# A change to a kernel

A Trainium2 kernel in raw Bass. Each change is traced through the code before it is run; then its result is given, and at the end why.

## The inputs

The reference program's inputs, by name, type and shape:

~~~text
L0_attn_hidden_states: float32 [4, 1024, 128]
L0_attn_Wq: float32 [128, 128]
L0_attn_bq: float32 [128]
L0_attn_Wk: float32 [8, 128]
L0_attn_Wv: float32 [8, 128]
L0_attn_bv: float32 [8]
L0_attn_Wo: float32 [128, 128]
L0_attn_bo: float32 [128]
L0_ffn_w_gate: int32 [384, 128]
L0_ffn_w_up: int32 [384, 128]
L0_ffn_w_down: int32 [128, 384]
L1_attn_Wq: float32 [128, 128]
L1_attn_bq: float32 [128]
L1_attn_Wk: float32 [128, 128]
L1_attn_bk: float32 [128]
L1_attn_Wv: float32 [128, 128]
L1_attn_bv: float32 [128]
L1_attn_Wo: float32 [128, 128]
L1_attn_bo: float32 [128]
L1_attn_beta: float32 [1]
L1_ffn_w_gate: int32 [384, 128]
L1_ffn_w_up: int32 [384, 128]
L1_ffn_w_down: int32 [128, 384]
~~~

## The kernel

This version passes the check below. Parts that the changes do not touch are left out, as marked.

~~~python
import numpy as np
import concourse.bass as bass
from concourse import mybir
from contextlib import ExitStack
F32 = mybir.dt.float32
BF16 = mybir.dt.bfloat16
I32 = mybir.dt.int32
ACT = mybir.ActivationFunctionType
ALU = mybir.AluOpType
AX = mybir.AxisListType
ds = bass.ds
B, T, D = 4, 1024, 128
P = 128
H0, HD = 16, 8
HID = 384
BLK = HID // P
NT = B * T // P
TPC = 4
CH = TPC * P
NC = B * T // CH
EPS = 1e-5
W_SCALE = float(np.float32(1.0 / 127.0))
Q_SCALE = HD ** -0.5
HG = 2
HPG = H0 // HG
PAIRS = B * HG
UNITS = 2 * PAIRS
KT = T // P
GROUPS = KT * 2
A_STEPS = TPC * HPG
AHEAD = 12
PROWS = 6 * HD
UP = 64
MROWS = 2
ARENA = 44 * CH
W_Q0, W_O0, W_Q1, W_K1, W_V1, W_O1, W_KV0 = range(7)
W_GATE, W_UP, W_DOWN = (7, 16), (10, 19), (13, 22)
NW = 25
def build(nc, x_in, Wq0, bq0, Wk0, Wv0, bv0, Wo0, bo0, wg0, wu0, wd0,
          Wq1, bq1, Wk1, bk1, Wv1, bv1, Wo1, bo1, beta1, wg1, wu1, wd1, out):
    ctx = ExitStack()
    with ctx:
        def sb(name, shape, dt=F32):
            return ctx.enter_context(nc.sbuf_tensor(name, shape, dt))
        def sem(name):
            return ctx.enter_context(nc.semaphore(name))
        q_near = nc.dram_tensor("q_near", [HD, 2, UNITS, HPG, CH], BF16, kind="Internal").ap()
        q_far = nc.dram_tensor("q_far", [HD, 2, UNITS, HPG, CH], BF16, kind="Internal").ap()
        k_near = nc.dram_tensor("k_near", [PAIRS, HD, 2, 2 * T], BF16, kind="Internal").ap()
        k_far = nc.dram_tensor("k_far", [PAIRS, HD, 2 * T], BF16, kind="Internal").ap()
        c_scr = nc.dram_tensor("c_scr", [PAIRS, 2, P, CH], F32, kind="Internal").ap()
        r_scr = nc.dram_tensor("r_scr", [PAIRS, 2, 4, 2, CH], F32, kind="Internal").ap()
        n_scr = nc.dram_tensor("n_scr", [PAIRS, P // HG, T], F32, kind="Internal").ap()
# ... lines 54 to 57 left out
        c_rd = c_scr.rearrange("i u (g r) t -> i u g r t", r=32)
        xres = sb("xres", [P, NT, D])
        xnT = sb("xnT", [P, B * T])
        wT = sb("wT", [P, NW, D])
        ident = sb("ident", [P, P])
        pair = sb("pair", [P, P])
        nmr = sb("nmr", [P, 2 * TPC])
        ones_row = sb("ones_row", [MROWS, T], BF16)
        bo_b = sb("bo_b", [P, 2, D])
        cols = sb("cols", [P, 24])
        bq0c, kvbc, bq1c, bk1c, bv1c = (cols[:, n:n + 1] for n in range(5))
        bq1s, bk1s, be = (cols[:, n:n + 1] for n in range(5, 8))
        q_bias, k_bias = cols[:, 8:9], cols[:, 9:10]
# ... lines 71 to 91 left out
        arena = sb("arena", [P, ARENA])
        def carve(buffer, at):
            at = [at]
            def part(words):
                at[0] += words
                assert at[0] <= buffer.shape[-1], (at, buffer.shape)
                return buffer[:, at[0] - words:at[0]]
            return part
# ... lines 100 to 117 left out
        def two(n=1):
            return part(2 * n * CH).rearrange("p (s n t) -> p s n t", s=2, n=n)[:, :, 0 if n == 1 else slice(0, n), :]
        hid1, silu1, up1 = two(BLK), two(), two()
        (s_q, s_qn, s_k, s_kn, kv, kvn, c_kv, c_kvn, c_k, c_kn, p1, p2, p3, p4, attn) = (
            two() for _ in range(15))
        result = two().rearrange("p s (n d) -> p s n d", d=D)
        cn = qa[:].rearrange("p s h t -> p (s h t)").bitcast(F32)[:, 0:T]
        xn1 = qa[:].rearrange("p s h t -> p (s h t)").bitcast(F32)[:, T:2 * T].rearrange("p (n d) -> p n d", d=D)
        x1 = part(T).rearrange("p (n d) -> p n d", d=D)
        bt = 2 * TPC
        stats1, mv1 = stats[:, 0:bt, :], mv[:, 0:bt, :]
        ps = ctx.enter_context(nc.psum_tensor("ps", [P, 8, CH], F32))
        ident_ready = sem("ident_ready")
        consts_ready = sem("consts_ready")
        x_loaded = [sem(f"x_loaded{n}") for n in range(NC)]
        w_loaded = sem("w_loaded")
        wi_loaded = sem("wi_loaded")
        small_loaded = sem("small_loaded")
# ... lines 136 to 179 left out
        ctx_n_ready = sem("ctx_n_ready")
# ... lines 181 to 194 left out
        xnT1_ready = sem("xnT1_ready")
        x1_biased = sem("x1_biased")
        qk1_done = sem("qk1_done")
        v1_done = sem("v1_done")
# ... lines 199 to 203 left out
        den_step = sem("den_step")
        den_done = sem("den_done")
        num_step = sem("num_step")
        rden_ready = sem("rden_ready")
        attn_ready = sem("attn_ready")
        out_stored = [sem(f"out_stored{n}") for n in range(2)]
        block = ctx.enter_context(nc.Block())
        def wait(eng, s, count):
            if not isinstance(count, int) or count > 0:
                eng.wait_ge(s, count)
        def address(eng, *aps):
            for ap in aps:
                if not isinstance(ap.offset, int):
                    eng.compute_val(ap.offset * mybir.dt.size(ap.dtype))
        def pairs(body):
            for i in range(PAIRS):
                body(i)
        def batches(body):
            for b in range(B):
                body(b)
        def is_first(b):
            return isinstance(b, int) and b == 0
        def is_last(b):
            return isinstance(b, int) and b == B - 1
        def is_last_pair(i):
            return isinstance(i, int) and i == PAIRS - 1
        def gu_bank(layer, at):
            return 4 + at % GU_BANKS[layer]
        def b_bank(g, k):
            return 4 + (4 * g + k) % 3
        def weigh(eng, op, tc, total, other, runs, s, n):
            for dst, q, run in ((total, s_q, runs[0]), (other, s_qn, runs[1])):
                op(dst[:, tc, :], q[:, tc, :], run[:, tc, :], ALU.mult).then_inc(s, 1)
            eng.wait_ge(s, n + 2)
            op(total[:, tc, :], total[:, tc, :], other[:, tc, :], ALU.add).then_inc(s, 1)
        def split_max(eng, ops, u):
            par = u % 2
            src, parts = nm_turned[:, par, :], nm_parts[:, par, :, :]
            eng.wait_ge(negmax_turned, u + 1)
            wait(eng, m_in[par], 16 * M_LOADS * (u // 2))
            ops.tensor_copy(parts[:, 0, :], src).then_inc(nm_step, 1)
            eng.wait_ge(nm_step, MROWS * u + 1)
            ops.tensor_tensor(parts[:, 1, :], src, parts[:, 0, :], ALU.subtract).then_inc(nm_step, 1)
# ... lines 247 to 269 left out
            def store_k(b, g, stored):
                rows = k_parts[32 * b:32 * b + HD, :, :]
                near = rows[:, 1:3, :].rearrange("p n t -> p (n t)").unsqueeze(1).broadcast_to([HD, 2, 2 * T])
                sp.dma_start(k_near[HG * b + g, :, :, :], near).then_inc(stored, 16)
                sp.dma_start(k_far[HG * b + g, :, :], rows[:, 0:2, :].rearrange("p n t -> p (n t)")).then_inc(stored, 16)
            def store_q(c, g):
                b, tc = divmod(c, 2)
                rows = slice(HPG * HD * g, HPG * HD * (g + 1))
                sp.wait_ge(q_step, 4 * c + 4)
                u = 2 * (HG * b + g) + tc
                for scr, j, m in ((q_near, 0, 0), (q_near, 1, 1), (q_far, 0, 0), (q_far, 1, 2)):
                    dst = scr[:, j, u, :, :].rearrange("d h t -> h d t")
                    sp.dma_start(dst, q_parts[rows, tc, m, :]).then_inc(q_stored[tc][g], 16)
            def stacks(q_dst, k_dst, low, i, par):
                qn = qn_rd[:, ds(2 * i + par, 1), :].broadcast_to([2 * HD, 2, HPG * CH])
                qf = qf_rd[:, ds(2 * i + par, 1), :].squeeze(1)
                kn = kn_rd[ds(i, 1)].squeeze(0)
                kf = kf_rd[ds(i, 1)].squeeze(0)
                address(sp, qn, qf, kn, kf)
                near, far = slice(low, low + 4 * HD), slice(low + 4 * HD, low + PROWS)
                return [(q_dst[near, par, :, :].rearrange("p h t -> p (h t)"), qn),
                        (q_dst[far, par, :, :].rearrange("p h t -> p (h t)"), qf),
                        (k_dst[near, par, :], kn), (k_dst[far, par, :], kf)]
            def load_a(i, par):
                u = 2 * i + par
                moves = stacks(qa, ka, UP, i, par)
                wait(sp, a_scores, A_STEPS * (u - 1))
                for dst, src in moves:
                    sp.dma_start(dst, src).then_inc(a_in[par], 16)
            def load_b(i, par):
                u = 2 * i + par
                moves = stacks(qb, kb, 0, i, par)
                moves.append((v_st[:, par, :, :, :].rearrange("p k s c -> p (k s c)"),
                              v_all[:, ds(i, 1), :, :, :].rearrange("p i k s c -> p (i k s c)")))
                wait(sp, pv_done, GROUPS * (u - 1))
                for dst, src in moves:
                    sp.dma_start(dst, src).then_inc(b_in[par], 16)
            def load_m(i, par):
                u = 2 * i + par
                sp.wait_ge(nm_step, MROWS * (u + 1))
                for p in range(MROWS):
                    for blk in range(MBLK):
                        dst = qb[PROWS + p:PROWS + p + 1, par, :, :].rearrange("p h (n b c) -> p (h n) b c", b=MBLK, c=32)
                        sp.dma_start(dst[:, :, blk, :],
                                     nm_parts[32 * blk:32 * blk + 32, par, p, :]).then_inc(m_in[par], 16)
            def store_ctx(i, par):
                dst = c_scr[ds(i, 1), par, :, :].squeeze(0)
                address(sp, dst)
                sp.wait_ge(ctx_taken, 2 * i + par + 1)
                sp.dma_start(dst, ctx_raw[:, par, :]).then_inc(ctx_stored[par], 16)
            def load_sums(p):
                src = c_scr[ds(p, 1), :, :, :]
                src = bass.AP(tensor=c_scr.tensor, offset=src.offset + 16 * CH,
                              ap=[[32 * CH, 8], [64, 16], [1, 64]])
                address(sp, src)
                for n in range(2):
                    sp.wait_ge(ctx_stored[n], 16 * (p + 1))
                sp.dma_start(sums[:, :], src).then_inc(sums_in, 16)
            def store_rsum(p):
                dst = r_scr[ds(p, 1)].squeeze(0).rearrange("u g s (a t) -> (u g s a) t", t=64)
                address(sp, dst)
                sp.wait_ge(rsum_ready, p + 1)
                sp.dma_start(dst, rsum[:, :]).then_inc(rsum_stored, 16)
            def load_ctx(p):
                moves = []
                for par in range(2):
                    for s in range(2):
                        rows = slice(32 * s, 32 * s + 32)
                        moves.append((ctx_in[rows, par, :], c_rd[ds(p, 1), par, :, 8 * s:8 * s + 8, :].squeeze(0)))
                        moves.append((rec_in[rows, par, :], r_scr[ds(p, 1), par, :, s, :].squeeze(0).unsqueeze(1)
                                      .broadcast_to([4, HD, CH])))
                address(sp, *(src for _, src in moves))
                sp.wait_ge(rsum_stored, 16 * (p + 1))
                for dst, src in moves:
                    sp.dma_start(dst, src).then_inc(ctx_loaded, 16)
            def store_ctx_n(p):
                dst = n_scr[ds(p, 1)].squeeze(0)
                address(sp, dst)
                sp.wait_ge(ctx_n_ready, p + 1)
                sp.dma_start(dst, ctx_n.rearrange("p u t -> p (u t)")).then_inc(ctx_n_stored, 16)
# ... lines 350 to 380 left out
            def load_cn(b):
                src = n_scr[ds(2 * b, 2)].rearrange("i r t -> (i r) t")
                if b == 0:
                    sp.wait_ge(a_scores, A_STEPS * UNITS)
                sp.wait_ge(ctx_n_stored, 16 * min(2 * b + 2, PAIRS))
                wait(sp, proj_done, 2 * b)
                sp.dma_start(cn, src).then_inc(cn_loaded, 16)
# ... lines 388 to 414 left out
            def store(b, tc):
                dst = out[ds(b, 1), tc * CH:(tc + 1) * CH, :].squeeze(0).rearrange("(n p) d -> p n d", p=P)
                address(sp, dst)
                sp.wait_ge(x_added[1], 2 * b + tc + 1)
                sp.dma_start(dst, result[:, tc, :, :]).then_inc(out_stored[tc], 16)
# ... lines 420 to 433 left out
        def add_y0(pool, c):
            pool.wait_ge(y_taken, c + 1)
            pool.wait_ge(x_biased, c + 1)
            tiles = xres[:, TPC * c:TPC * (c + 1), :]
            nc.gpsimd.tensor_tensor(tiles, tiles, y_sb[:, c % 2, :].rearrange("p (n d) -> p n d", d=D),
                                    ALU.add).then_inc(x_added[0], 1)
        @block.gpsimd
        def _(pool):
# ... lines 442 to 445 left out
            nc.gpsimd.memset(ones_row[:, :], 1.0).then_inc(consts_ready, 1)
            nc.gpsimd.memset(pair[:, :], 0.0).then_inc(consts_ready, 1)
            pool.wait_ge(wz_ready, 1)
            def col(v):
                return v.rearrange("(d a) -> d a", a=1)
# ... lines 451 to 462 left out
            pool.dma_start(bo_b[:, 1, :], bo1.partition_broadcast(P)).then_inc(small_loaded, 16)
            nc.gpsimd.memset(v_all[:, :, :, :, :], 0.0).then_inc(v_ones, 1)
            pool.wait_ge(v_ones, 1)
            for s in range(2):
                nc.gpsimd.memset(v_all[:, :, :, s, 16 + s:17 + s], 1.0).then_inc(v_ones, 1)
            pool.wait_ge(small_loaded, 16 * 15)
            pool.wait_ge(consts_ready, 2)
            own = ident[:, :].rearrange("p (h e) -> p h e", e=2)
            both = pair[:, :].rearrange("p (h e) -> p h e", e=2)
            for e in range(2):
                nc.gpsimd.tensor_tensor(both[:, :, e], own[:, :, 0], own[:, :, 1], ALU.add).then_inc(pair_ready, 1)
            def bias_x(c):
                pool.wait_ge(xn_ready, TPC * (c + 1))
                tiles = xres[:, TPC * c:TPC * (c + 1), :]
                nc.gpsimd.tensor_tensor(tiles, tiles, bo_b[:, 0, :].unsqueeze(1).broadcast_to([P, TPC, D]),
                                        ALU.add).then_inc(x_biased, 1)
            def hidden(layer, c, tc, act_g, up, hid, blocks=range(BLK)):
                wait(pool, y_done[layer], c - 1)
                for k in blocks:
                    n = BLK * c + k
                    slot = (BLK * tc + k) % 2
                    pool.wait_ge(gu_taken[layer], 2 * n + 2)
                    nc.gpsimd.tensor_tensor(hid[:, tc, k, :], act_g[:, slot, :], up[:, slot, :],
                                            ALU.mult).then_inc(h_ready[layer], 1)
            for c in range(NC):
                split = c if c > 1 else None
# ... lines 489 to 497 left out
            add_y0(pool, NC - 1)
            def normalise(p):
                pool.wait_ge(ctx_loaded, 128 * (p + 1))
                wait(pool, ctx_n_stored, 16 * p)
                nc.gpsimd.tensor_tensor(ctx_n, ctx_in, rec_in, ALU.mult).then_inc(ctx_n_ready, 1)
            for p in range(PAIRS):
                split_max(pool, nc.gpsimd, 2 * p + 1)
                if p:
                    normalise(p - 1)
                if p < PAIRS - 1:
                    split_max(pool, nc.gpsimd, 2 * p + 2)
            def combine(b, tc):
                c = 2 * b + tc
                pool.wait_ge(scans, 3 * c + 1)
                if not (is_last(b) and tc == 1):
                    wait(pool, den_done, c - 1)
                    nc.gpsimd.tensor_tensor(p3[:, tc, :], s_q[:, tc, :], c_k[:, tc, :],
                                            ALU.mult).then_inc(den_step, 1)
                pool.wait_ge(scans, 3 * c + 3)
                wait(pool, attn_ready, c - 1)
                weigh(pool, nc.gpsimd.tensor_tensor, tc, p1, p2, (c_kv, c_kvn), num_step, 3 * c)
            def bias_x1(b):
                pool.wait_ge(proj_added, 2 * b + 2)
                for n in range(2):
                    nc.gpsimd.tensor_tensor(xres[:, ds(bt * b + TPC * n, TPC), :], x1[:, TPC * n:TPC * n + TPC, :],
                                            bo_b[:, 1, :].unsqueeze(1).broadcast_to([P, TPC, D]),
                                            ALU.add).then_inc(x1_biased, 1)
            def mix(b):
                if b == 0:
                    bias_x1(0)
                for tc in range(2):
                    hidden(1, 2 * b + tc, tc, silu1, up1, hid1)
                    combine(b, tc)
                    if is_first(b) and tc == 0:
                        normalise(PAIRS - 1)
                if not is_last(b):
                    bias_x1(b + 1)
            batches(mix)
        @block.scalar
        def _(act):
# ... lines 538 to 542 left out
            for n, (g, u, d) in enumerate(((wg0, wu0, wd0), (wg1, wu1, wd1))):
                at = 9 * n
                act.dma_start(w_int[:, at:at + 3, :], g.rearrange("(n p) d -> p n d", p=P)).then_inc(wi_loaded, 16)
                act.dma_start(w_int[:, at + 3:at + 6, :], u.rearrange("(n p) d -> p n d", p=P)).then_inc(wi_loaded, 16)
                act.dma_start(w_int[:, at + 6:at + 9, :], d.rearrange("p (n d) -> p n d", d=D)).then_inc(wi_loaded, 16)
            act.wait_ge(stats_step, 2 * NT + 1)
            nc.scalar.activation(rstd[:, :], vare[:, :], ACT.Sqrt).then_inc(std_ready, 1)
            for g in range((NW + 3) // 4):
                n = min(4, NW - 4 * g)
                act.wait_ge(w_turned, g + 1)
                nc.scalar.copy(wT[:, 4 * g:4 * g + n, :], ps[:, g % 2, 0:n * D].rearrange("p (n d) -> p n d", d=D)
                               ).then_inc(w_ready, 1)
            def silu_and_up(layer, n, at, act_g, up):
                slot = at % 2
                wait(act, h_ready[layer], n - 1)
                for r in range(2):
                    act.wait_ge(gu_done[layer], 2 * n + r + 1)
                    src = ps[:, gu_bank(layer, 2 * at + r), :]
                    if r == 0:
                        nc.scalar.activation(act_g[:, slot, :], src, ACT.Silu).then_inc(gu_taken[layer], 1)
                    else:
                        nc.scalar.copy(up[:, slot, :], src).then_inc(gu_taken[layer], 1)
            for c in range(NC):
                act.wait_ge(x_turned, c + 1)
                nc.scalar.copy(xnT[:, c * CH:(c + 1) * CH], ps[:, 2 + c % 2, :]).then_inc(xnT_ready, 1)
                if c % 2 and c // 2 in range(1, 1 + EARLY):
                    silu_and_up(0, c // 2 - 1, c // 2 - 1, silu0, up0)
# ... lines 570 to 579 left out
            def take_y0(c):
                act.wait_ge(y_done[0], c + 1)
                wait(act, x_added[0], c - 1)
                nc.scalar.copy(y_sb[:, c % 2, :], ps[:, 7, :]).then_inc(y_taken, 1)
            for c in range(NC):
                split = c if c > 1 else None
# ... lines 586 to 595 left out
            def std1(b):
                act.wait_ge(ln_step, LN_STEPS * b + bt + 1)
                nc.scalar.activation(rstd[:, 0:bt], vare[:, 0:bt], ACT.Sqrt).then_inc(std1_ready, 1)
            def normalise1(b):
                act.wait_ge(ln_step, LN_STEPS * (b + 1))
                wait(act, x1_turned, 2 * b)
                for t in range(bt):
                    nc.scalar.activation(xn1[:, t, :], x1[:, t, :], ACT.Identity, bias=nmr[:, t:t + 1],
                                         scale=rstd[:, t:t + 1]).then_inc(xn1_ready, 1)
            def take_xnT1(b):
                for n in range(2):
                    act.wait_ge(x1_turned, 2 * b + n + 1)
                    nc.scalar.copy(xnT[:, n * CH:(n + 1) * CH], ps[:, 3 - n, :]).then_inc(xnT1_ready, 1)
            def take_ctx(i, par):
                u = 2 * i + par
                act.wait_ge(pv_done, GROUPS * (u + 1))
                wait(act, ctx_stored[par], 16 * i)
                nc.scalar.copy(ctx_raw[:, par, :], ps[:, 7, :]).then_inc(ctx_taken, 1)
            def exps(i):
                for g in range(2 * GROUPS):
# ... lines 616 to 627 left out
                    if is_last_pair(i) and g == TURN_AT - 1:
                        normalise1(0)
                    if is_last_pair(i) and g == TURN_AT:
                        take_xnT1(0)
            pairs(exps)
            take_ctx(PAIRS - 1, 1)
            def mix(b):
                for tc in range(2):
                    c = 2 * b + tc
                    act.wait_ge(qk1_done, 2 * c + 1)
                    wait(act, num_step, 3 * (c - 1))
                    nc.scalar.activation(s_q[:, tc, :], ps[:, 0, :], ACT.Sigmoid, bias=q_bias,
                                         scale=be).then_inc(sig_ready, 1)
                    nc.scalar.activation(s_qn[:, tc, :], ps[:, 0, :], ACT.Sigmoid, bias=nq_bias,
                                         scale=nbe).then_inc(sig_ready, 1)
                    act.wait_ge(qk1_done, 2 * c + 2)
                    wait(act, scans, 3 * (c - 1))
                    nc.scalar.activation(s_k[:, tc, :], ps[:, 0, :], ACT.Sigmoid, bias=k_bias,
                                         scale=be).then_inc(sig_ready, 1)
                    nc.scalar.activation(s_kn[:, tc, :], ps[:, 0, :], ACT.Sigmoid, bias=nk_bias,
                                         scale=nbe).then_inc(sig_ready, 1)
                    if tc == 1 and not is_last(b):
                        std1(b + 1)
                    for k in range(BLK):
                        silu_and_up(1, BLK * c + k, BLK * tc + k, silu1, up1)
                if not is_last(b):
                    normalise1(b + 1)
                    take_xnT1(b + 1)
            batches(mix)
        @block.vector
        def _(dve):
            nc.vector.memset(w_nat[:, W_KV0, :], 0.0)
            nc.vector.memset(cols[:, :], 0.0).then_inc(wz_ready, 1)
            def invert_std(r, v, t, s, n):
                nc.vector.reciprocal(r, r).then_inc(s, 1)
                dve.wait_ge(s, n + 1)
                nc.vector.tensor_tensor(t, r, r, ALU.mult).then_inc(s, 1)
                dve.wait_ge(s, n + 2)
                nc.vector.scalar_tensor_tensor(out=t, in0=t, scalar=-0.5, in1=v, op0=ALU.mult,
                                               op1=ALU.mult).then_inc(s, 1)
                dve.wait_ge(s, n + 3)
                nc.vector.scalar_tensor_tensor(out=r, in0=t, scalar=1.5, in1=r, op0=ALU.add,
                                               op1=ALU.mult).then_inc(s, 1)
                dve.wait_ge(s, n + 4)
            for t in range(NT):
# ... lines 673 to 680 left out
            dve.wait_ge(wi_loaded, 16 * 6)
            nc.vector.tensor_scalar(w_nat[:, 7:NW, :], w_int[:, :, :], W_SCALE, None, ALU.mult).then_inc(w_cast, 1)
            dve.wait_ge(std_ready, 1)
            invert_std(rstd[:, :], vare[:, :], tmp32[:, :], stats_step, 2 * NT + 1)
            for t in range(NT):
                nc.vector.tensor_scalar(xn[:, t, :], xres[:, t, :], mv[:, t, 0:1], rstd[:, t:t + 1],
                                        ALU.subtract, ALU.mult).then_inc(xn_ready, 1)
            dve.wait_ge(small_loaded, 16 * 15)
            nc.vector.tensor_scalar(bq0c, bq0c, Q_SCALE, None, ALU.mult).then_inc(bq_scaled, 1)
            for n, s in enumerate((W_Q1, W_K1)):
                dve.wait_ge(w_ready, 1)
# ... lines 692 to 695 left out
                nc.vector.tensor_copy(v[:, :, 0], t).then_inc(wdiff_ready, 1)
                nc.vector.tensor_scalar(v[:, :, 1], t, -1.0, None, ALU.mult).then_inc(wdiff_ready, 1)
            dve.wait_ge(kvT_ready, 2)
            nc.vector.tensor_copy(k_parts[:, 1, :], kvT[:, :]).then_inc(k_split, 1)
# ... lines 700 to 716 left out
            def max_step(a, pos):
                par, s = divmod(pos, A_STEPS)
                tt, h = divmod(s, HPG)
                dve.wait_ge(a_scores, a + 1)
                slot = 2 * (pos % 2)
                nc.vector.tensor_reduce(negmax[:, par, h, tt:tt + 1], ps[:, slot:slot + 2, :], AX.XY,
                                        ALU.max, negate=True).then_inc(max_taken, 1)
            def turn_max(i, par):
                u = 2 * i + par
                dve.wait_ge(max_taken, A_STEPS * (u + 1))
                wait(dve, nm_step, MROWS * (u - 1))
                nc.vector.transpose(nm_turned[:, par, :], negmax[:, par, :, :].rearrange("p h t -> p (h t)")
                                    ).then_inc(negmax_turned, 1)
# ... lines 730 to 734 left out
            def invert_sums(p):
                dve.wait_ge(sums_in, 16 * (p + 1))
                wait(dve, rsum_stored, 16 * p)
                nc.vector.reciprocal(rsum[:, :], sums[:, :]).then_inc(rsum_ready, 1)
# ... lines 739 to 755 left out
            dve.wait_ge(be_step, 2)
            nc.vector.tensor_tensor(q_bias, dq_b, be, ALU.mult).then_inc(be_step, 1)
            nc.vector.tensor_tensor(k_bias, dk_b, be, ALU.mult).then_inc(be_step, 1)
            nc.vector.tensor_scalar(nbe, be, -1.0, None, ALU.mult).then_inc(be_step, 1)
            dve.wait_ge(be_step, 4)
            nc.vector.tensor_scalar(nq_bias, q_bias, -1.0, None, ALU.mult).then_inc(be_step, 1)
            nc.vector.tensor_scalar(nk_bias, k_bias, -1.0, None, ALU.mult).then_inc(be_step, 1)
            def add_proj(b, n):
                if n == 0:
                    wait(dve, xn1_ready, bt * b)
                    wait(dve, x1_biased, 2 * b)
                dve.wait_ge(proj_done, 2 * b + n + 1)
                nc.vector.tensor_tensor(x1[:, TPC * n:TPC * n + TPC, :], xres[:, ds(bt * b + TPC * n, TPC), :],
                                        ps[:, 3, :].rearrange("p (n d) -> p n d", d=D),
                                        ALU.add).then_inc(proj_added, 1)
            def statistics(b):
                dve.wait_ge(proj_added, 2 * b + 2)
                for t in range(bt):
                    nc.vector.bn_stats(stats1[:, t, :], x1[:, t, :]).then_inc(bn_step, 1)
                dve.wait_ge(bn_step, bt * (b + 1))
                for t in range(bt):
                    nc.vector.bn_aggr(mv1[:, t, :], stats1[:, t, :]).then_inc(ln_step, 1)
                dve.wait_ge(ln_step, LN_STEPS * b + bt)
                nc.vector.tensor_scalar(vare[:, 0:bt], mv1[:, :, 1], EPS, None, ALU.add).then_inc(ln_step, 1)
            def normalise(b):
                dve.wait_ge(std1_ready, b + 1)
                invert_std(rstd[:, 0:bt], vare[:, 0:bt], tmp32[:, 0:bt], ln_step, LN_STEPS * b + bt + 1)
                nc.vector.scalar_tensor_tensor(out=nmr[:, :], in0=mv1[:, :, 0], scalar=-1.0, in1=rstd[:, 0:bt],
                                               op0=ALU.mult, op1=ALU.mult).then_inc(ln_step, 1)
            def linear_attention(b, tc):
                c = 2 * b + tc
                dve.wait_ge(v1_done, c + 1)
                dve.wait_ge(sig_ready, 4 * c + 4)
                for dst, k in ((kv, s_k), (kvn, s_kn)):
                    nc.vector.scalar_tensor_tensor(out=dst[:, tc, :], in0=ps[:, 2, :], scalar=bv1c,
                                                   in1=k[:, tc, :], op0=ALU.add, op1=ALU.mult
                                                   ).then_inc(kv_ready, 1)
                dve.wait_ge(kv_ready, 2 * c + 2)
                wait(dve, num_step, 3 * (c - 1))
                wait(dve, den_step, c - 1)
                wait(dve, scans, 3 * c)
                for dst, k in ((c_k, s_k), (c_kv, kv), (c_kvn, kvn)):
                    start = 0.0 if tc == 0 else dst[:, 0, CH - 1:CH]
                    nc.vector.tensor_tensor_scan(dst[:, tc, :], ps[:, ONES_BANK, :], k[:, tc, :], start,
                                                 ALU.mult, ALU.add).then_inc(scans, 1)
            def last_den():
                c = 2 * B - 1
                dve.wait_ge(scans, 3 * c + 1)
                dve.wait_ge(den_done, c)
                nc.vector.tensor_tensor(p3[:, 1, :], s_q[:, 1, :], c_k[:, 1, :], ALU.mult).then_inc(den_step, 1)
            def divide(b, tc):
                c = 2 * b + tc
                dve.wait_ge(den_done, c + 1)
                nc.vector.reciprocal(p4[:, tc, :], ps[:, DEN_BANK, :]).then_inc(rden_ready, 1)
                dve.wait_ge(num_step, 3 * c + 3)
                wait(dve, y_done[1], c - 1)
                dve.wait_ge(rden_ready, c + 1)
                nc.vector.tensor_tensor(attn[:, tc, :], p1[:, tc, :], p4[:, tc, :], ALU.mult).then_inc(attn_ready, 1)
            def add_y1(tc, b):
                wait(dve, out_stored[tc], 16 * b)
                dve.wait_ge(x1_biased, 2 * b + 2)
                dve.wait_ge(y_done[1], 2 * b + tc + 1)
                nc.vector.tensor_tensor(result[:, tc, :, :], xres[:, ds(bt * b + TPC * tc, TPC), :],
                                        ps[:, 7, :].rearrange("p (n d) -> p n d", d=D),
                                        ALU.add).then_inc(x_added[1], 1)
# ... lines 821 to 825 left out
            dve.wait_ge(exp_done, 4 * UNITS * GROUPS)
            nc.vector.memset(ps[:, ONES_BANK, :], 1.0).then_inc(ones_ready, 1)
            dve.wait_ge(ones_ready, 1)
            def mix(b):
                if not is_last(b):
                    add_proj(b + 1, 0)
                linear_attention(b, 0)
                if not is_first(b):
                    divide(b - 1, 1)
                    add_y1(0, b - 1)
                if not is_last(b):
                    add_proj(b + 1, 1)
                    statistics(b + 1)
                linear_attention(b, 1)
                if is_last(b):
                    last_den()
                else:
                    normalise(b + 1)
                divide(b, 0)
                if not is_first(b):
                    add_y1(1, b - 1)
            batches(mix)
            divide(B - 1, 1)
            for tc in range(2):
                add_y1(tc, B - 1)
        @block.tensor
        def _(pe):
            def turn(dst, src):
                return nc.tensor.transpose(dst, src, ident[:, :])
# ... lines 855 to 857 left out
            for g in range((NW + 3) // 4):
# ... lines 859 to 861 left out
                for n in range(4 * g, min(4 * g + 4, NW)):
                    last = turn(ps[:, g % 2, (n % 4) * D:(n % 4 + 1) * D], w_nat[:, n, :])
                last.then_inc(w_turned, 1)
            def gate_or_up(layer, n, at, rhs):
                k, r = at // 2 % BLK, at % 2
                wait(pe, gu_taken[layer], n + 1 - GU_BANKS[layer])
                nc.tensor.matmul(ps[:, gu_bank(layer, at), :], wT[:, (W_GATE, W_UP)[r][layer] + k, :], rhs,
                                 start=True, stop=True).then_inc(gu_done[layer], 1)
            def swiglu0(n):
                c, r = divmod(n, 2 * BLK + TPC)
# ... lines 872 to 876 left out
                elif r >= 2 * BLK and c > 0:
                    t = r - 2 * BLK
                    if t == 0:
                        pe.wait_ge(h_ready[0], BLK * c)
                        wait(pe, y_taken, c - 1)
                    for k in range(BLK):
                        last = nc.tensor.matmul(ps[:, 7, t * D:(t + 1) * D], hid0[:, (c - 1) % 2, k, t * P:(t + 1) * P],
                                                wT[:, W_DOWN[0] + k, :], start=(k == 0), stop=(k == BLK - 1))
                    if t == TPC - 1:
                        last.then_inc(y_done[0], 1)
            for c in range(NC):
                pe.wait_ge(xn_ready, TPC * (c + 1))
                wait(pe, xnT_ready, c - 1)
                for n in range(TPC):
                    last = turn(ps[:, 2 + c % 2, n * P:(n + 1) * P], xn[:, TPC * c + n, :])
                last.then_inc(x_turned, 1)
                if 2 <= c < 2 + 2 * EARLY:
                    if c == 2:
# ... lines 895 to 900 left out
            for h in range(2):
                for b in range(B):
                    last = nc.tensor.matmul(ps[32 * b:32 * b + 32, 6 + h, :], wT[:, W_KV0, 0:32],
                                            xnT[:, b * T + h * CH:b * T + (h + 1) * CH], start=True, stop=True)
                last.then_inc(kv_proj, 1)
            for c in range(NC):
                wait(pe, q_f32, c - 3)
# ... lines 908 to 917 left out
            def project_ctx(b, n):
                if n == 0:
                    pe.wait_ge(cn_loaded, 16 * (b + 1))
                    wait(pe, xnT1_ready, 2 * b)
                else:
                    pe.wait_ge(proj_added, 2 * b + 1)
                for t in range(TPC):
                    last = nc.tensor.matmul(ps[:, 3, t * D:(t + 1) * D],
                                            cn[:, n * CH + t * P:n * CH + (t + 1) * P], wT[:, W_O0, :],
                                            start=True, stop=True)
                last.then_inc(proj_done, 1)
            def turn_xn1(b, n):
                pe.wait_ge(xn1_ready, bt * b + TPC * (n + 1))
                if n == 0:
                    pe.wait_ge(proj_added, 2 * b + 2)
                else:
                    wait(pe, kv_ready, 4 * b)
                for t in range(TPC):
                    last = turn(ps[:, 3 - n, t * P:(t + 1) * P], xn1[:, n * TPC + t, :])
                last.then_inc(x1_turned, 1)
            def a_half(a, pos, loads, half):
                par, s = divmod(pos, A_STEPS)
                tt, h = divmod(s, HPG)
                rows = slice(UP, UP + PROWS)
                if half == 0:
                    if s == 0:
                        pe.wait_ge(a_in[par], A_LOADS * (loads + 1))
                    wait(pe, max_taken, a - 1)
                mm = nc.tensor.matmul(ps[:, 2 * (pos % 2) + half, :], qa[rows, par, h, tt * P:(tt + 1) * P],
                                      ka[rows, par, half * CH:(half + 1) * CH], start=True, stop=True)
                if half == 1:
                    mm.then_inc(a_scores, 1)
            def a_step(a, pos, loads):
                for half in range(2):
                    a_half(a, pos, loads, half)
            def b_score(i, g, k):
# ... lines 954 to 961 left out
                if j != 2:
                    wait(pe, exp_done, 4 * n + k - (1 if j < 2 else 2))
                nc.tensor.matmul(ps[:, b_bank(g, k), :], kb[rows, par, kt * P:(kt + 1) * P],
                                 qb[rows, par, 4 * slot + k, :], start=True, stop=True
                                 ).then_inc(b_scores, 1)
            def pv(i, g, half):
                n = 2 * GROUPS * i + g
                par, u_g = divmod(g, GROUPS)
                kt, slot = divmod(u_g, 2)
                cols = slice(half * CH // 2, (half + 1) * CH // 2)
                pe.wait_ge(exp_done, 4 * n + 4)
                if u_g == 0:
                    wait(pe, ctx_taken, 2 * i + par)
                for q in range(4):
                    last = nc.tensor.matmul(ps[32 * q:32 * q + 32, 7, cols], v_st[:, par, kt, slot, :],
                                            probs[:, g % 2, q, cols], start=(u_g == 0 and half == 0),
                                            stop=(u_g == GROUPS - 1 and half == 1), skip_group_check=True)
                if half == 1:
                    last.then_inc(pv_done, 1)
            for n in range(2 * EARLY, PIECES_FIRST):
                swiglu0(n)
# ... lines 983 to 990 left out
            pe.wait_ge(kb_ones, 32)
            pe.wait_ge(gu_taken[0], 2 * BLK * NC)
            pe.wait_ge(y_taken, NC)
            def main(i):
# ... lines 995 to 1013 left out
                    if is_last_pair(i) and g == TURN_AT:
                        for n in range(2):
                            turn_xn1(0, n)
            pairs(main)
            for half in range(2):
                pv(PAIRS - 1, 2 * GROUPS - 1, half)
            def qkv(b, tc):
                c = 2 * b + tc
                rhs = xnT[:, tc * CH:(tc + 1) * CH]
                if tc == 0:
                    pe.wait_ge(xnT1_ready, 2 * b + 2)
                wait(pe, sig_ready, 4 * c)
                nc.tensor.matmul(ps[:, 0, :], wT[:, W_Q1, :], rhs, start=True, stop=True).then_inc(qk1_done, 1)
                wait(pe, kv_ready, 2 * c)
                nc.tensor.matmul(ps[:, 2, :], wT[:, W_V1, :], rhs, start=True, stop=True).then_inc(v1_done, 1)
                pe.wait_ge(sig_ready, 4 * c + 2)
                nc.tensor.matmul(ps[:, 0, :], wT[:, W_K1, :], rhs, start=True, stop=True).then_inc(qk1_done, 1)
            def pair_sums(b, tc):
                c = 2 * b + tc
                pe.wait_ge(den_step, c + 1)
                wait(pe, rden_ready, c)
                nc.tensor.matmul(ps[:, DEN_BANK, :], pair[:, :], p3[:, tc, :], start=True, stop=True
                                 ).then_inc(den_done, 1)
            def gates_and_ups(b, tc, blocks=range(2 * BLK)):
                for r in blocks:
                    at = 2 * BLK * tc + r
                    gate_or_up(1, 4 * BLK * b + at, at, xnT[:, tc * CH:(tc + 1) * CH])
            def project(b, tc):
                c = 2 * b + tc
                pe.wait_ge(h_ready[1], BLK * (c + 1))
                pe.wait_ge(attn_ready, c + 1)
                wait(pe, x_added[1], c)
                for n in range(TPC):
                    dst = ps[:, 7, n * D:(n + 1) * D]
                    for k in range(BLK):
                        nc.tensor.matmul(dst, hid1[:, tc, k, n * P:(n + 1) * P], wT[:, W_DOWN[1] + k, :],
                                         start=(k == 0), stop=False)
                    last = nc.tensor.matmul(dst, attn[:, tc, n * P:(n + 1) * P], wT[:, W_O1, :],
                                            start=False, stop=True)
                last.then_inc(y_done[1], 1)
            pe.wait_ge(ctx_taken, UNITS)
            pe.wait_ge(wdiff_ready, 6)
            pe.wait_ge(pair_ready, 2)
            def mix(b):
                qkv(b, 0)
                if not is_last(b):
                    project_ctx(b + 1, 0)
                if not is_first(b):
                    pair_sums(b - 1, 1)
                    project(b - 1, 0)
                gates_and_ups(b, 0)
                if not is_last(b):
                    project_ctx(b + 1, 1)
                qkv(b, 1)
                if not is_first(b):
                    project(b - 1, 1)
                gates_and_ups(b, 1, range(TPC))
                pair_sums(b, 0)
                gates_and_ups(b, 1, range(TPC, 2 * BLK))
                if not is_last(b):
                    for n in range(2):
                        turn_xn1(b + 1, n)
            batches(mix)
            pair_sums(B - 1, 1)
            for tc in range(2):
                project(B - 1, tc)
A_LOADS, B_LOADS = 16 * 4, 16 * 5
MBLK = P // 32
M_LOADS = MROWS * MBLK
START_A = A_STEPS + AHEAD
EARLY = 2
PIECES_STEPS = 44
PIECES_FIRST = 16
TURN_MAX = (A_STEPS - AHEAD) // 2
PROJECT_AT, STD_AT, TURN_AT = 13, 17, 21
LN_STEPS = 2 * TPC + 1 + 5
GU_BANKS = (3, 2)
DEN_BANK, ONES_BANK = 1, 6
_INS = ['L0_attn_hidden_states', 'L0_attn_Wq', 'L0_attn_bq', 'L0_attn_Wk', 'L0_attn_Wv', 'L0_attn_bv',
# ... lines 1093 to 1095 left out
def kernel(**inputs):
# ... lines 1097 to 1102 left out
    for name in _INS:
        a = _np.ascontiguousarray(inputs[name])
        arrays[f"in_{name}_dram"] = a
        args.append(nc.dram_tensor(f"in_{name}_dram", a.shape, _mybir.dt.from_np(a.dtype), kind="ExternalInput").ap())
    args.append(nc.dram_tensor("out_0_dram", (B, T, D), F32, kind="ExternalOutput").ap())
# ... lines 1108 to 1111 left out
~~~

## The check

Each version is built for the chip and then run in the instruction-level simulator with its race detector on. The run must end, and the outputs must be finite and agree with the reference within bounds. A version can fail by a data race, a semaphore race, a deadlock, NaN or inf, wrong values, a read of memory that it has not written, or a refusal by the build. The simulator fills memory that was never written with NaN and refuses most reads of bytes that still belong to an earlier tile. The race detector takes semaphore waits and drains, with what follows from them, as order. Queue order serves between TensorE's matmuls and transposes, except in the row-tile case below; on another engine it does not order a compute instruction's write after an earlier compute instruction's read, whatever the distance. It also counts as data races, when nothing orders them, two engines on one PSUM bank and 32-partition quadrant, reads included; two matmuls from different row tiles of one tiling mode into one bank and quadrant; and two Pool instructions in which different Q7 cores both read or both write the same 16 partitions, the cores being counted from each operand's start partition. A wait on an engine's compute instruction covers its earlier compute instructions. Most reads of SBUF or PSUM bytes last written under another tensor's name are refused, padding included.

## Change 1, to the kernel above

~~~diff
--- before.py
+++ after.py
@@ -61,6 +61,7 @@
         wT = sb("wT", [P, NW, D])
         ident = sb("ident", [P, P])
         pair = sb("pair", [P, P])
+        table = sb("table", [P, 1])
         nmr = sb("nmr", [P, 2 * TPC])
         ones_row = sb("ones_row", [MROWS, T], BF16)
         bo_b = sb("bo_b", [P, 2, D])
@@ -126,6 +127,9 @@
         x1 = part(T).rearrange("p (n d) -> p n d", d=D)
         bt = 2 * TPC
         stats1, mv1 = stats[:, 0:bt, :], mv[:, 0:bt, :]
+        def xnT1(b, n):
+            at = b % 2 * T + n * CH
+            return xnT[:, at:at + CH]
         ps = ctx.enter_context(nc.psum_tensor("ps", [P, 8, CH], F32))
         ident_ready = sem("ident_ready")
         consts_ready = sem("consts_ready")
@@ -506,13 +510,14 @@
                     normalise(p - 1)
                 if p < PAIRS - 1:
                     split_max(pool, nc.gpsimd, 2 * p + 2)
-            def combine(b, tc):
+            def den_product(b, tc):
                 c = 2 * b + tc
                 pool.wait_ge(scans, 3 * c + 1)
-                if not (is_last(b) and tc == 1):
-                    wait(pool, den_done, c - 1)
-                    nc.gpsimd.tensor_tensor(p3[:, tc, :], s_q[:, tc, :], c_k[:, tc, :],
-                                            ALU.mult).then_inc(den_step, 1)
+                wait(pool, den_done, c - 1)
+                nc.gpsimd.tensor_tensor(p3[:, tc, :], s_q[:, tc, :], c_k[:, tc, :],
+                                        ALU.mult).then_inc(den_step, 1)
+            def numerator(b, tc):
+                c = 2 * b + tc
                 pool.wait_ge(scans, 3 * c + 3)
                 wait(pool, attn_ready, c - 1)
                 weigh(pool, nc.gpsimd.tensor_tensor, tc, p1, p2, (c_kv, c_kvn), num_step, 3 * c)
@@ -526,8 +531,10 @@
                 if b == 0:
                     bias_x1(0)
                 for tc in range(2):
+                    if not (is_last(b) and tc == 1):
+                        den_product(b, tc)
                     hidden(1, 2 * b + tc, tc, silu1, up1, hid1)
-                    combine(b, tc)
+                    numerator(b, tc)
                     if is_first(b) and tc == 0:
                         normalise(PAIRS - 1)
                 if not is_last(b):
@@ -603,9 +610,13 @@
                     nc.scalar.activation(xn1[:, t, :], x1[:, t, :], ACT.Identity, bias=nmr[:, t:t + 1],
                                          scale=rstd[:, t:t + 1]).then_inc(xn1_ready, 1)
             def take_xnT1(b):
+                if b == 1:
+                    act.wait_ge(ctx_n_ready, PAIRS)
                 for n in range(2):
                     act.wait_ge(x1_turned, 2 * b + n + 1)
-                    nc.scalar.copy(xnT[:, n * CH:(n + 1) * CH], ps[:, 3 - n, :]).then_inc(xnT1_ready, 1)
+                    nc.scalar.copy(xnT1(b, n), ps[:, 3 - n, :]).then_inc(xnT1_ready, 1)
+            def load_table(func):
+                nc.scalar.activation(table[:, :], table[:, :], func)
             def take_ctx(i, par):
                 u = 2 * i + par
                 act.wait_ge(pv_done, GROUPS * (u + 1))
@@ -631,6 +642,7 @@
                         take_xnT1(0)
             pairs(exps)
             take_ctx(PAIRS - 1, 1)
+            load_table(ACT.Sigmoid)
             def mix(b):
                 for tc in range(2):
                     c = 2 * b + tc
@@ -648,15 +660,20 @@
                                          scale=nbe).then_inc(sig_ready, 1)
                     if tc == 1 and not is_last(b):
                         std1(b + 1)
+                    load_table(ACT.Silu)
                     for k in range(BLK):
+                        if tc == 1 and not is_last(b) and k == 2:
+                            take_xnT1(b + 1)
                         silu_and_up(1, BLK * c + k, BLK * tc + k, silu1, up1)
-                if not is_last(b):
-                    normalise1(b + 1)
-                    take_xnT1(b + 1)
+                        if tc == 1 and not is_last(b) and k == 0:
+                            normalise1(b + 1)
+                    if not (is_last(b) and tc == 1):
+                        load_table(ACT.Sigmoid)
             batches(mix)
         @block.vector
         def _(dve):
             nc.vector.memset(w_nat[:, W_KV0, :], 0.0)
+            nc.vector.memset(table[:, :], 0.0)
             nc.vector.memset(cols[:, :], 0.0).then_inc(wz_ready, 1)
             def invert_std(r, v, t, s, n):
                 nc.vector.reciprocal(r, r).then_inc(s, 1)
@@ -782,7 +799,7 @@
                 invert_std(rstd[:, 0:bt], vare[:, 0:bt], tmp32[:, 0:bt], ln_step, LN_STEPS * b + bt + 1)
                 nc.vector.scalar_tensor_tensor(out=nmr[:, :], in0=mv1[:, :, 0], scalar=-1.0, in1=rstd[:, 0:bt],
                                                op0=ALU.mult, op1=ALU.mult).then_inc(ln_step, 1)
-            def linear_attention(b, tc):
+            def products(b, tc):
                 c = 2 * b + tc
                 dve.wait_ge(v1_done, c + 1)
                 dve.wait_ge(sig_ready, 4 * c + 4)
@@ -790,6 +807,8 @@
                     nc.vector.scalar_tensor_tensor(out=dst[:, tc, :], in0=ps[:, 2, :], scalar=bv1c,
                                                    in1=k[:, tc, :], op0=ALU.add, op1=ALU.mult
                                                    ).then_inc(kv_ready, 1)
+            def running_sums(b, tc):
+                c = 2 * b + tc
                 dve.wait_ge(kv_ready, 2 * c + 2)
                 wait(dve, num_step, 3 * (c - 1))
                 wait(dve, den_step, c - 1)
@@ -829,18 +848,20 @@
             def mix(b):
                 if not is_last(b):
                     add_proj(b + 1, 0)
-                linear_attention(b, 0)
+                products(b, 0)
+                running_sums(b, 0)
                 if not is_first(b):
                     divide(b - 1, 1)
                     add_y1(0, b - 1)
                 if not is_last(b):
                     add_proj(b + 1, 1)
                     statistics(b + 1)
-                linear_attention(b, 1)
+                products(b, 1)
+                if not is_last(b):
+                    normalise(b + 1)
+                running_sums(b, 1)
                 if is_last(b):
                     last_den()
-                else:
-                    normalise(b + 1)
                 divide(b, 0)
                 if not is_first(b):
                     add_y1(1, b - 1)
@@ -1017,17 +1038,18 @@
             pairs(main)
             for half in range(2):
                 pv(PAIRS - 1, 2 * GROUPS - 1, half)
-            def qkv(b, tc):
+            def qv(b, tc):
                 c = 2 * b + tc
-                rhs = xnT[:, tc * CH:(tc + 1) * CH]
                 if tc == 0:
                     pe.wait_ge(xnT1_ready, 2 * b + 2)
                 wait(pe, sig_ready, 4 * c)
-                nc.tensor.matmul(ps[:, 0, :], wT[:, W_Q1, :], rhs, start=True, stop=True).then_inc(qk1_done, 1)
+                nc.tensor.matmul(ps[:, 0, :], wT[:, W_Q1, :], xnT1(b, tc), start=True, stop=True).then_inc(qk1_done, 1)
                 wait(pe, kv_ready, 2 * c)
-                nc.tensor.matmul(ps[:, 2, :], wT[:, W_V1, :], rhs, start=True, stop=True).then_inc(v1_done, 1)
+                nc.tensor.matmul(ps[:, 2, :], wT[:, W_V1, :], xnT1(b, tc), start=True, stop=True).then_inc(v1_done, 1)
+            def key(b, tc):
+                c = 2 * b + tc
                 pe.wait_ge(sig_ready, 4 * c + 2)
-                nc.tensor.matmul(ps[:, 0, :], wT[:, W_K1, :], rhs, start=True, stop=True).then_inc(qk1_done, 1)
+                nc.tensor.matmul(ps[:, 0, :], wT[:, W_K1, :], xnT1(b, tc), start=True, stop=True).then_inc(qk1_done, 1)
             def pair_sums(b, tc):
                 c = 2 * b + tc
                 pe.wait_ge(den_step, c + 1)
@@ -1037,42 +1059,46 @@
             def gates_and_ups(b, tc, blocks=range(2 * BLK)):
                 for r in blocks:
                     at = 2 * BLK * tc + r
-                    gate_or_up(1, 4 * BLK * b + at, at, xnT[:, tc * CH:(tc + 1) * CH])
+                    gate_or_up(1, 4 * BLK * b + at, at, xnT1(b, tc))
             def project(b, tc):
                 c = 2 * b + tc
                 pe.wait_ge(h_ready[1], BLK * (c + 1))
-                pe.wait_ge(attn_ready, c + 1)
                 wait(pe, x_added[1], c)
                 for n in range(TPC):
-                    dst = ps[:, 7, n * D:(n + 1) * D]
                     for k in range(BLK):
-                        nc.tensor.matmul(dst, hid1[:, tc, k, n * P:(n + 1) * P], wT[:, W_DOWN[1] + k, :],
-                                         start=(k == 0), stop=False)
-                    last = nc.tensor.matmul(dst, attn[:, tc, n * P:(n + 1) * P], wT[:, W_O1, :],
-                                            start=False, stop=True)
+                        nc.tensor.matmul(ps[:, 7, n * D:(n + 1) * D], hid1[:, tc, k, n * P:(n + 1) * P],
+                                         wT[:, W_DOWN[1] + k, :], start=(n == 0 and k == 0), stop=False,
+                                         skip_group_check=True)
+                pe.wait_ge(attn_ready, c + 1)
+                for n in range(TPC):
+                    last = nc.tensor.matmul(ps[:, 7, n * D:(n + 1) * D], attn[:, tc, n * P:(n + 1) * P], wT[:, W_O1, :],
+                                            start=False, stop=(n == TPC - 1), skip_group_check=True)
                 last.then_inc(y_done[1], 1)
             pe.wait_ge(ctx_taken, UNITS)
             pe.wait_ge(wdiff_ready, 6)
             pe.wait_ge(pair_ready, 2)
             def mix(b):
-                qkv(b, 0)
+                qv(b, 0)
                 if not is_last(b):
                     project_ctx(b + 1, 0)
                 if not is_first(b):
                     pair_sums(b - 1, 1)
+                key(b, 0)
+                if not is_first(b):
                     project(b - 1, 0)
                 gates_and_ups(b, 0)
+                qv(b, 1)
                 if not is_last(b):
                     project_ctx(b + 1, 1)
-                qkv(b, 1)
+                pair_sums(b, 0)
+                key(b, 1)
                 if not is_first(b):
                     project(b - 1, 1)
                 gates_and_ups(b, 1, range(TPC))
-                pair_sums(b, 0)
-                gates_and_ups(b, 1, range(TPC, 2 * BLK))
                 if not is_last(b):
                     for n in range(2):
                         turn_xn1(b + 1, n)
+                gates_and_ups(b, 1, range(TPC, 2 * BLK))
             batches(mix)
             pair_sums(B - 1, 1)
             for tc in range(2):
~~~

### Trace

1. Hunks in order.
 - `table` [P,1] F32 is new.
 - `xnT1(b, n)` picks columns `b % 2 * T + n * CH` of `xnT`.
 - Pool: `combine` splits into `den_product` (p3, `den_step`) and `numerator` (p1, p2, `num_step`); the first now precedes `hidden`.
 - ACT: `take_xnT1` gains `ctx_n_ready >= PAIRS` for b = 1 and writes `xnT1(b, n)`. `load_table` is added. `normalise1` and `take_xnT1` move between the `silu_and_up` calls.
 - DVE: memset of `table`; `linear_attention` splits into `products` and `running_sums`, with `normalise(b + 1)` between them for tc = 1.
 - PE: `qkv` splits into `qv` and `key`; `project` reorders its matmuls and start flags in bank 7; `mix` has a new order.

2. Who writes `table` first? `nc.vector.memset(table[:, :], 0.0)` stands before the memset of `cols`, whose increment is `wz_ready`. ACT later does `act.wait_ge(stats_step, 2 * NT + 1)`, a wait on a later DVE instruction, which covers the memset. Values start at 0, then sigmoid gives 0.5, then silu; all stay finite. The operands are SBUF on ScalarE, which is legal.

3. Do the in-place `load_table` calls race with each other, having no increment? Take c = 0. Sigmoid load, then the two s_q activations raise `sig_ready` to 2. PE `key` waits `4 * c + 2` = 2 and then raises `qk1_done` to 2. ACT waits 2 before s_k. That round trip covers the Sigmoid load before the Silu load.
 From Silu to the next Sigmoid: at k = 2, `silu_and_up` waits `h_ready[1] >= n - 1` with n = 2, that is 1. Pool raises h_ready to 1 only after `gu_taken >= 2`, from ACT instructions behind the Silu load. For c = 1, k = 2, n = 5: h_ready 4 means item 3, behind `gu_taken >= 8`, again after that chunk's Silu load. The general c gives 3c + 1, item 3c. Every pair of loads is ordered.

4. `xnT1` bounds and overwrite. The largest end is T + 2 * CH = 2048, within 4096 columns. b = 2 writes columns 0 to 1023, last read by batch 0's matmuls. ACT waits `x1_turned` 5 first; that comes from `turn_xn1(2, 0)` in PE mix(1), behind every batch 0 matmul. Likewise b = 3 against b = 1. The write for b = 1 waits `x1_turned` 3, behind all layer 0 matmuls that read `xnT`.

5. Do columns T to 2T hold something else by then? The added `ctx_n_ready` wait points to views carved there. `normalise` reads `ctx_in` and `rec_in` and raises that semaphore, so all eight pairs' reads are finished. Lines 100 to 117, with the carving, are left out; whether `ctx_n` itself, still being stored, lies there is not shown. Nothing printed makes it a fault.

6. Does that wait hang? Pool runs `normalise(PAIRS - 1)` in mix(0) after `numerator(0, 0)`, which needs scans 3 and chunk 0's `gu_taken`. ACT reaches `take_xnT1(1)` after chunk 0's silus and chunk 1's k = 0 and 1. So ACT has already given Pool what it needs. SP's order is partly left out; the printed `load_ctx` waits only on `rsum_stored`, and `load_cn(2)` on `proj_done` 4, which PE gives before.

7. Batch 0 by hand across engines. PE `qv(0,0)`, `project_ctx(1,0)`, `key(0,0)` at sig 2, then gates. `qv(0,1)` waits kv_ready 2, from `products(0,0)`. `project_ctx(1,1)` waits proj_added 3, from `add_proj(1,0)`, which DVE issues first. `pair_sums(0,0)` waits den_step 1, from `den_product(0,0)` at scans 1. `key(0,1)` waits sig 6, for which ACT needs chunk 0's silus; gates(0,0) are already issued.
 DVE `products(0,1)` waits sig 8, then `normalise(1)` waits `std1_ready`; ACT issues `std1(1)` straight after s_k. No circle yet.

8. The new interleaving of gates and turns. PE issues n = 6 to 9; n = 9 waits gu_taken 8, which ACT gives at k = 0. ACT then runs `normalise1(1)`, needing DVE `normalise(1)`, then k = 1 with gu_done 10. PE `turn_xn1(1, n)` waits xn1_ready 12 and 16, and kv_ready 4 from `products(0,1)`. ACT `take_xnT1(1)` follows, then PE n = 10, 11 wait gu_taken 9 and 10, both met by k = 1. ACT k = 2 waits h_ready 4: Pool passes `den_product(0,1)` at scans 4, from `running_sums(0,1)`, which depends on no later PE work. It closes.

9. Middle batch, b = 1. `pair_sums(0,1)` waits den_step 2 and rden_ready 1; `divide(0,0)` is at the end of DVE mix(0). `key(1,0)` waits sig 10; s_q there needs num_step 3. `project(0,0)` needs attn_ready 1. Pool `hidden` for c = 2 needs y_done 1, issued before gates(1,0). `pair_sums(1,0)` needs rden_ready 2 from `divide(0,1)`, which stands after `running_sums(1,0)` and needs num_step 6. `project(0,1)` needs x_added 1 from `add_y1(0,0)`, before `products(1,1)` on DVE. Every source is earlier.

10. Last batch. Pool skips `den_product(3,1)`. `last_den` waits den_done 7, from `pair_sums(3,0)` with den_step 7 and rden_ready 6 (`divide(2,1)`). Its increment makes den_step 8 only after Pool's seven, so no ambiguous wait arises. `pair_sums(3,1)` needs rden_ready 7, from `divide(3,0)`. Then both projects finish.

11. Does the single start in `project` sum correctly? Four column groups share bank 7. `start=(n == 0 and k == 0)` clears the bits; the Trainium skill's PSUM page says that first_mm clears the whole 2 KiB bank in the written quadrants, and M = 128 writes all four. For n = 1, k = 0 the bits are clear, so it overwrites; k = 1, 2 and `attn` add. No other bank 7 write lies between. `x_added[1] >= c` orders DVE's previous read. The group check is skipped.

12. Other overwrites. p3 slot tc: `den_done >= c - 1` covers the read at c - 2. s_q: `num_step` 3(c - 1) follows the Pool's earlier den product. c_k: the waits on `den_step` c - 1 and `num_step` stay in `running_sums`. kv at c: DVE has waited scans 3(c - 1) in the previous `running_sums`, covering the c - 2 readers. nmr: `std1_ready` comes after the earlier `normalise1`. hid1: y_done c - 1 fires after the last matmul, covering the hid1 reads before it.

13. PSUM banks. Bank 2: the turn for n = 1 waits kv_ready 4(b + 1), and `qv(b+1, 0)` waits both xnT1_ready counts. Bank 3: `project_ctx(b+2, 0)` waits xnT1_ready 2(b + 2); the turn for n = 0 waits proj_added. Bank 0 keeps sig 4c and 4c + 2. Bank 1 keeps `rden_ready`. No unordered pair is found.

14. Weighing: no certain fault is met. The riskiest access is the ACT write to `xnT` columns T to 2T for b = 1, closed by `act.wait_ge(ctx_n_ready, PAIRS)` as far as printed lines show. The forecast is a pass, with the left-out carving as the remaining doubt.

Verdict before the run: it passes the check (chance of passing: 83 in 100).

### Result

The version passed the check. It also gave the right result on a Trainium2 chip.

## Why change 1 passed

A near version read memory that it had not written, or went out of bounds:

~~~text
RuntimeError: Attempt to read data for sbuf tensor table (id: 11) accessed memory that's uninitialized
~~~

From that version to this one:

~~~diff
--- before.py
+++ after.py
@@ -674,4 +674,5 @@
         def _(dve):
             nc.vector.memset(w_nat[:, W_KV0, :], 0.0)
+            nc.vector.memset(table[:, :], 0.0)
             nc.vector.memset(cols[:, :], 0.0).then_inc(wz_ready, 1)
             def invert_std(r, v, t, s, n):
@@ -1067,9 +1068,10 @@
                     for k in range(BLK):
                         nc.tensor.matmul(ps[:, 7, n * D:(n + 1) * D], hid1[:, tc, k, n * P:(n + 1) * P],
-                                         wT[:, W_DOWN[1] + k, :], start=(k == 0), stop=False)
+                                         wT[:, W_DOWN[1] + k, :], start=(n == 0 and k == 0), stop=False,
+                                         skip_group_check=True)
                 pe.wait_ge(attn_ready, c + 1)
                 for n in range(TPC):
                     last = nc.tensor.matmul(ps[:, 7, n * D:(n + 1) * D], attn[:, tc, n * P:(n + 1) * P], wT[:, W_O1, :],
-                                            start=False, stop=True)
+                                            start=False, stop=(n == TPC - 1), skip_group_check=True)
                 last.then_inc(y_done[1], 1)
             pe.wait_ge(ctx_taken, UNITS)
~~~

The weak place is the new tensor `table`. `nc.scalar.activation(table[:, :], table[:, :], func)` reads what it writes, and nothing else in the kernel fills it, so its first call needs an earlier writer. That writer is `nc.vector.memset(table[:, :], 0.0)`. It stands at the head of the DVE program, before the `cols` memset that increments `wz_ready`. ACT reaches `load_table(ACT.Sigmoid)` only after `take_ctx(PAIRS - 1, 1)`, and long before that it has waited on a DVE count, `act.wait_ge(stats_step, 2 * NT + 1)`. By the check's rule that a wait on an engine's compute instruction covers its earlier compute instructions, the memset is finished by then.

The near version lacks this memset. Its message names exactly this tensor: "Attempt to read data for sbuf tensor table (id: 11) accessed memory that's uninitialized". The rule that decides is the check's own: an activation's read of float32 memory that was never written is refused, even where, as here, the value reaches no output.

The other lines that differ, the flags in `project`, have no part in this message: the refused read comes before any `project` matmul. They matter for the pass all the same. With `start=(k == 0)` and the group check still skipped, each later column group would clear the bits of bank 7, and the `attn` matmuls of the first three groups would then overwrite their sums, by the rule that step 11 applies.

The later in-place calls stay ordered through `qk1_done` and `h_ready[1]`, whose increments lie behind the preceding table load.

The trace in hindsight. The forecast was right. Step 2 decided it: it names the writer of `table`, the memset before `wz_ready`, and the ACT wait that covers it; the near version's message confirms that this line is needed. The recounted values hold, among them gu_taken 8, xn1_ready 12 and 16 and kv_ready 4 in step 8, and rden_ready 6 and 7 in step 10.

Step 2 relied on `stats_step` increments partly in left-out lines. Step 5 rested on the left-out carving and left open whether `ctx_n` lies in columns T to 2T; the passing run met no such race in the simulator, and the chip gave the right result. Step 6 rested on partly unseen SP order; the run ended, which settles that doubt.

To carry over. When a change adds a scratch tensor that an instruction reads and writes in place only for a side effect such as a table load, look for a first writer and for the wait that puts it before the first read.
